# A change to a kernel

A Trainium2 kernel in Tile. Each change is traced through the code before it is run; then its result is given, and at the end why.

## The inputs

The reference program's inputs, by name, type and shape:

~~~text
L0_attn_x: float32 [8, 256, 128]
L0_attn_W_q: float32 [128, 128]
L0_attn_W_k: float32 [128, 128]
L0_attn_W_v: float32 [128, 128]
L0_ffn_Wr1: float32 [128, 64]
L0_ffn_br1: float32 [64]
L0_ffn_ln_scale: float32 [64]
L0_ffn_ln_bias: float32 [64]
L0_ffn_Wr2: float32 [64, 8]
L0_ffn_br2: float32 [8]
L0_ffn_W1: float32 [8, 128, 1024]
L0_ffn_b1: float32 [8, 1024]
L0_ffn_W2: float32 [8, 512, 128]
L0_ffn_b2: float32 [8, 128]
L1_attn_conv1_w: float32 [512, 1, 5]
L1_attn_conv1_b: float32 [512]
L1_attn_conv2_w: float32 [128, 4, 5]
L1_attn_conv2_b: float32 [128]
L1_attn_ln0_g: float32 [128]
L1_attn_ln0_b: float32 [128]
L1_attn_Wq: float32 [4, 128, 128]
L1_attn_bq: float32 [4, 128]
L1_attn_Wk: float32 [4, 128, 128]
L1_attn_bk: float32 [4, 128]
L1_attn_Wv: float32 [4, 128, 128]
L1_attn_bv: float32 [4, 128]
L1_attn_lnA_g: float32 [4, 128]
L1_attn_lnA_b: float32 [4, 128]
L1_attn_W1: float32 [128, 512]
L1_attn_b1: float32 [512]
L1_attn_W2: float32 [512, 128]
L1_attn_b2: float32 [128]
L1_attn_ln2_g: float32 [128]
L1_attn_ln2_b: float32 [128]
L1_ffn_w1_w: float32 [512, 128]
L1_ffn_w1_s: float32 [512]
L1_ffn_w2_w: float32 [512, 128]
L1_ffn_w2_s: float32 [512]
L1_ffn_h1_w: float32 [512, 512]
L1_ffn_h1_s: float32 [512]
L1_ffn_h2_w: float32 [512, 512]
L1_ffn_h2_s: float32 [512]
L1_ffn_w3_w: float32 [128, 512]
L1_ffn_w3_s: float32 [128]
~~~

## The kernel

This version passes the check below.

~~~python
from contextlib import ExitStack
import numpy as np
import concourse.bass as bass
import concourse.tile as tile
from concourse import mybir
from concourse._compat import with_exitstack
from concourse.masks import make_identity
F32 = mybir.dt.float32
I32 = mybir.dt.int32
AF = mybir.ActivationFunctionType
ALU = mybir.AluOpType
AX = mybir.AxisListType
PSUM = bass.MemoryType.PSUM
P = 128
B, N, D = 8, 256, 128
T = B * N
NB = 4
TB = T // NB
NT = TB // P
BB = TB // N
E, F = 8, 512
FC = F // P
R = 64
L, NH = 4, 16
HD = D // NH
J, KW = 4, 5
PADN = N + KW - 1
CG = 32
NG = D // CG
SHIFT = 0.21
K = 2
TS = 256
SH = TS // P
NTT = T // P
NX = (K * T + E * (TS - 1)) // TS
SLOTS = NX * TS
WP = {"w1": (0, 2 * F), "w2": (2 * F, 2 * F + FC * D)}
WP["b1"] = (WP["w2"][1], WP["w2"][1] + 2 * FC)
WP["b2"] = (WP["b1"][1], WP["b1"][1] + D)
WPACK = WP["b2"][1]
HALVES = np.concatenate([np.arange(0, D, 2), np.arange(1, D, 2)])
_COLS = [
    ("conv1_b", NG), ("conv2_b", 1),
    ("bq", L), ("bk", L), ("ln0_g", 1), ("ln0_b", 1), ("lnA_g", L), ("lnA_b", L), ("fb1", FC), ("fb2", 1), ("w1_s", FC), ("w2_s", FC), ("h1_s", FC), ("h2_s", FC), ("w3_s", 1),
]
_ROWS = [
    ("br1", R), ("br2", E), ("bv", L * D), ("ln2_g", D), ("ln2_b", D),
]
_TABS = [
    ("cosT", N), ("sinT", N), ("cos", NT * D), ("ssin", NT * D), ("rot", D), ("turned", 1), ("heads", D), ("head", NH), ("rev", E),
    ("before", P), ("iota", P), ("token", NTT), ("later", E * NTT), ("full", E * T // TS),
]
def _offsets(spec):
    at, found = 0, {}
    for name, n in spec:
        found[name] = (at, at + n)
        at += n
    return found, at
COLS, N_COLS = _offsets(_COLS)
ROWS, N_ROWS = _offsets(_ROWS)
TABS, N_TABS = _offsets(_TABS)
def _tables():
    inv = np.float32(1.0) / np.float32(10000.0) ** (np.arange(0, D, 2, dtype=np.float32) / np.float32(D))
    freqs = np.repeat(np.arange(N, dtype=np.float32)[:, None] * inv[None, :], 2, axis=-1).astype(np.float32)
    cos, sin = np.cos(freqs)[:, HALVES], np.sin(freqs)[:, HALVES]
    ssin = sin * np.where(np.arange(D) < D // 2, -1.0, 1.0).astype(np.float32)
    rot = np.zeros((D, D), np.float32)
    even = np.arange(D // 2)
    rot[even + D // 2, even] = -1.0
    rot[even, even + D // 2] = 1.0
    head = (HALVES[:, None] // HD == np.arange(NH)[None, :]).astype(np.float32)
    heads = np.repeat(head, HD, axis=1) / np.float32(N)
    def every(a):
        return np.tile(np.asarray(a, np.float32), (P, 1))
    def by_token(a):
        return np.tile(a.reshape(N // P, P, D).transpose(1, 0, 2).reshape(P, -1), (1, BB))
    parts = {
        "turned": SHIFT * rot.sum(axis=0)[:, None],
        "cosT": cos.T, "sinT": sin.T, "cos": by_token(cos), "ssin": by_token(ssin), "rot": rot, "heads": heads,
        "head": head / np.float32(N), "rev": every(np.arange(E, 0, -1)),
        "before": np.triu(np.ones((P, P)), 1), "iota": every(np.arange(P)),
        "token": np.arange(NTT)[None, :] * P + np.arange(P)[:, None],
        "later": every(np.tile(np.arange(NTT) > 0, E)), "full": every(np.tile(np.arange(T // TS) * TS / N, E)),
    }
    tabs = np.concatenate([parts[n] for n, _ in _TABS], axis=1).astype(np.float32)
    return np.ascontiguousarray(tabs)
@with_exitstack
def tile_network(ctx: ExitStack, tc: tile.TileContext, a: dict, out: bass.AP):
    nc = tc.nc
    const = ctx.enter_context(tc.tile_pool(name="const", bufs=1))
    stream = ctx.enter_context(tc.tile_pool(name="stream", bufs=12))
    feat = ctx.enter_context(tc.tile_pool(name="feat", bufs=7))
    hidp = ctx.enter_context(tc.tile_pool(name="hid", bufs=5))
    small = ctx.enter_context(tc.tile_pool(name="small", bufs=6))
    psp = ctx.enter_context(tc.tile_pool(name="ps", bufs=8, space=PSUM))
    first = ctx.enter_context(ExitStack())
    once = first.enter_context(tc.tile_pool(name="once", bufs=1))
    expp = first.enter_context(tc.tile_pool(name="experts", bufs=4))
    dram = ctx.enter_context(tc.tile_pool(name="dram", bufs=1, space=bass.MemoryType.DRAM))
    tmpp = first.enter_context(tc.tile_pool(name="tmp", bufs=10))
    def res():
        return stream.tile([P, NT, D], F32, tag="res", name="res")
    def featT():
        return feat.tile([P, TB], F32, tag="featT", name="featT")
    def hidden():
        return hidp.tile([P, J * BB * PADN], F32, tag="hid", name="hid")
    def tmp():
        return tmpp.tile([P, TB], F32, tag="tmp", name="tmp")
    def ps():
        return psp.tile([P, TB], F32, tag="ps", name="ps")
    def by_tile(ap, n=NT):
        return ap.rearrange("p (i d) -> p i d", i=n)
    def load(shape, src, tag, pool=const):
        t = pool.tile(shape, F32, tag=tag, name=tag)
        nc.gpsimd.dma_start(out=t, in_=src)
        return t
    def interleaved(chains, apart=0):
        chains = list(chains)
        results, going = [None] * len(chains), list(range(len(chains)))
        turn = 0
        while going:
            turn += 1
            for i in list(going):
                if turn <= i * apart:
                    continue
                try:
                    next(chains[i])
                except StopIteration as end:
                    results[i] = end.value
                    going.remove(i)
        return results
    ident = const.tile([P, P], F32, tag="ident", name="ident")
    make_identity(nc, ident)
    ones = const.tile([P, P], F32, tag="ones", name="ones")
    nc.gpsimd.memset(ones, 1.0 / N)
    shifts = const.tile([P, P], F32, tag="shifts", name="shifts")
    nc.gpsimd.memset(shifts, SHIFT)
    minus_half = const.tile([P, NT], F32, tag="minus_half", name="minus_half")
    nc.gpsimd.memset(minus_half, -0.5)
    xs = []
    for blk in range(NB):
        x = res()
        nc.sync.dma_start(
            out=x, in_=a["x"][blk * TB : (blk + 1) * TB, :].rearrange("(i p) d -> p i d", p=P)
        )
        xs.append(x)
    wqkv = load([P, 3 * D], a["wqkv"], "wqkv", once)
    wr1 = load([P, R], a["Wr1"], "wr1", once)
    wr2 = load([R, E], a["Wr2"], "wr2", once)
    lnr = load([R, 2], a["lnr"], "lnr", once)
    cols = load([P, N_COLS], a["cols"], "cols")
    rows = load([P, N_ROWS], a["rows"].partition_broadcast(P), "rows")
    tabs = load([P, N_TABS], a["tabs"], "tabs")
    wq = load([P, L, D], a["Wq"].rearrange("l d c -> d l c"), "wq")
    wk = load([P, L, D], a["Wk"].rearrange("l d c -> d l c"), "wk")
    wv = load([P, L, D], a["Wv"].rearrange("l d c -> d l c"), "wv")
    fw1 = load([P, F], a["fW1"], "fw1")
    fw2 = load([P, FC, D], a["fW2"].rearrange("(c p) d -> p c d", p=P), "fw2")
    g1 = load([P, F], a["w1T"], "g1")
    g2 = load([P, F], a["w2T"], "g2")
    gh1 = load([P, FC, F], a["h1T"].rearrange("(c p) o -> p c o", p=P), "gh1")
    gh2 = load([P, FC, F], a["h2T"].rearrange("(c p) o -> p c o", p=P), "gh2")
    g3 = load([P, FC, D], a["w3T"].rearrange("(c p) o -> p c o", p=P), "g3")
    def col(name, i=0):
        at = COLS[name][0] + i
        return cols[:, at : at + 1]
    def row(name, i=0, n=None):
        at, end = ROWS[name]
        n = n or end - at
        return rows[:, at + i * n : at + (i + 1) * n]
    def tab(name):
        return tabs[:, TABS[name][0] : TABS[name][1]]
    taps1 = load([P, KW, J * CG], a["taps1"].rearrange("p (k m) -> p k m", k=KW), "taps1")
    taps2 = load([P, NG, KW, CG], a["taps2"].rearrange("p (g k c) -> p g k c", g=NG, k=KW), "taps2")
    def rsqrt(src, n, op, scalar):
        v = small.tile([P, n], F32, tag=f"rs_v{n}", name="rs_v")
        nc.vector.tensor_scalar(v, src, scalar, None, op)
        half = small.tile([P, n], I32, tag=f"rs_i{n}", name="rs_i")
        nc.vector.tensor_single_scalar(half, v.bitcast(I32), 1, ALU.logical_shift_right)
        y = small.tile([P, n], F32, tag=f"rs_y{n}", name="rs_y")
        nc.vector.tensor_scalar(y.bitcast(I32), half, -1.0, float(0x5F3759DF), ALU.mult, ALU.add)
        nc.vector.tensor_scalar(v, v, -0.5, None, ALU.mult)
        t = small.tile([P, n], F32, tag=f"rs_t{n}", name="rs_t")
        for _ in range(3):
            nc.vector.tensor_mul(t, y, v)
            nc.vector.tensor_mul(t, t, y)
            nc.vector.scalar_tensor_tensor(y, t, 1.5, y, ALU.add, ALU.mult)
        return y
    def layernorm(dst, src, eps):
        width = src.shape[-1]
        stats = small.tile([P, NT, 6], F32, tag="stats", name="stats")
        mv = small.tile([P, NT, 2], F32, tag="mv", name="mv")
        for i in range(NT):
            nc.vector.bn_stats(stats[:, i, :], src[:, i, :])
            nc.vector.bn_aggr(mv[:, i, :], stats[:, i, :])
        rstd = rsqrt(mv[:, :, 1], NT, ALU.add, eps)
        for i in range(NT):
            nc.vector.tensor_scalar(
                dst[:, i, :], src[:, i, :], mv[:, i, 0:1], rstd[:, i : i + 1], ALU.subtract, ALU.mult
            )
    def normalised(dst, src, eps):
        mv = small.tile([P, NT, 2], F32, tag="mv", name="mv")
        stats = small.tile([P, NT, 6], F32, tag="stats", name="stats")
        for i in range(NT):
            nc.vector.bn_stats(stats[:, i, :], src[:, i, :])
            nc.vector.bn_aggr(mv[:, i, :], stats[:, i, :])
        rstd = small.tile([P, NT], F32, tag="rstd", name="rstd")
        nc.gpsimd.tensor_scalar_add(rstd, mv[:, :, 1], eps)
        nc.gpsimd.tensor_tensor(rstd, rstd, minus_half, ALU.pow)
        shift = small.tile([P, NT], F32, tag="shift", name="shift")
        nc.vector.scalar_tensor_tensor(shift, mv[:, :, 0], -1.0, rstd, ALU.mult, ALU.mult)
        for i in range(NT):
            nc.scalar.activation(
                dst[:, i, :], src[:, i, :], AF.Identity, bias=shift[:, i : i + 1], scale=rstd[:, i : i + 1]
            )
        return dst
    def transposed(src):
        p = ps()
        for i in range(NT):
            nc.tensor.transpose(p[:, i * P : (i + 1) * P], src[:, i, :], ident)
        return p
    def to_feat(src):
        p = transposed(src)
        t = featT()
        nc.scalar.copy(t, p)
        return t
    def scaled_feat(n, g, b):
        t = featT()
        nc.scalar.activation(t, transposed(n), AF.Identity, bias=b, scale=g)
        return t
    def to_tokens(srcT):
        p = ps()
        for i in range(NT):
            nc.tensor.transpose(p[:, i * P : (i + 1) * P], srcT[:, i * P : (i + 1) * P], ident)
        return by_tile(p)
    def dense(w, src, n_in=1):
        p = ps()
        for c in range(n_in):
            nc.tensor.matmul(p, lhsT=w(c), rhs=src(c), start=(c == 0), stop=(c == n_in - 1))
        return p
    def attention0(x):
        xT = to_feat(x)
        yield
        qkv = hidden()[:, : NT * 3 * D].rearrange("p (i s d) -> p i s d", i=NT, s=3)
        sums = small.tile([P, NT, 2], F32, tag="sums", name="sums")
        for i in range(NT):
            p = ps()
            nc.tensor.matmul(p[:, : 3 * D], lhsT=xT[:, i * P : (i + 1) * P], rhs=wqkv, start=True, stop=True)
            nc.scalar.copy(qkv[:, i].rearrange("p s d -> p (s d)"), p[:, : 3 * D])
        yield
        sq = once.tile([P, NT, 2, D], F32, tag="sq", name="sq", bufs=2)
        for i in range(NT):
            nc.vector.tensor_mul(sq[:, i], qkv[:, i, 0:2, :], qkv[:, i, 0:2, :])
        nc.vector.tensor_reduce(sums, sq, AX.X, ALU.add)
        rn = rsqrt(sums.rearrange("p i s -> p (i s)"), 2 * NT, ALU.max, 1e-24)
        yield
        kv = by_tile(tmp())
        for i in range(NT):
            nc.vector.scalar_tensor_tensor(
                kv[:, i, :], qkv[:, i, 1, :], rn[:, 2 * i + 1 : 2 * i + 2], qkv[:, i, 2, :], ALU.mult, ALU.mult
            )
        feats = ps()
        tiles = NT // BB
        for b in range(BB):
            for i in range(tiles):
                nc.tensor.matmul(
                    feats[:, b * D : (b + 1) * D], lhsT=ones, rhs=kv[:, b * tiles + i, :],
                    start=(i == 0), stop=(i == tiles - 1),
                )
        yield
        s = by_tile(tmp())
        for i in range(NT):
            b = i // tiles
            nc.vector.scalar_tensor_tensor(
                s[:, i, :], qkv[:, i, 0, :], rn[:, 2 * i : 2 * i + 1], feats[:, b * D : (b + 1) * D], ALU.mult, ALU.mult
            )
        nc.vector.tensor_add(s, s, x)
        y = res()
        layernorm(y, s, 1e-5)
        return y
    xs = interleaved(attention0(x) for x in xs)
    x1 = dram.tile([T, D], F32, tag="x1", name="x1")
    for blk in range(NB):
        nc.sync.dma_start(out=x1[blk * TB : (blk + 1) * TB, :].rearrange("(i p) d -> p i d", p=P), in_=xs[blk])
    logits = once.tile([P, NB * NT, E], F32, tag="logits", name="logits")
    xTs = [to_feat(x) for x in xs]
    def router(blk):
        p = ps()[:, : NT * R].rearrange("p (i r) -> p i r", i=NT)
        for i in range(NT):
            nc.tensor.matmul(p[:, i, :], lhsT=xTs[blk][:, i * P : (i + 1) * P], rhs=wr1, start=True, stop=True)
        h = tmp()[:, : NT * R].rearrange("p (i r) -> p i r", i=NT)
        nc.vector.tensor_add(h, p, row("br1").unsqueeze(1).to_broadcast([P, NT, R]))
        yield
        hn = tmp()[:, : NT * R].rearrange("p (i r) -> p i r", i=NT)
        layernorm(hn, h, 1e-6)
        yield
        pT = ps()
        for i in range(NT):
            nc.tensor.transpose(pT[:R, i * P : (i + 1) * P], hn[:, i, :], ident)
        hT = tmp()
        nc.scalar.activation(hT[:R, :], pT[:R, :], AF.Gelu_apprx_tanh, bias=lnr[:, 1:2], scale=lnr[:, 0:1])
        yield
        pl = ps()[:, : NT * E].rearrange("p (i e) -> p i e", i=NT)
        for i in range(NT):
            nc.tensor.matmul(pl[:, i, :], lhsT=hT[:R, i * P : (i + 1) * P], rhs=wr2, start=True, stop=True)
        nc.vector.tensor_add(
            logits[:, blk * NT : (blk + 1) * NT, :], pl, row("br2").unsqueeze(1).to_broadcast([P, NT, E])
        )
    interleaved(router(blk) for blk in range(NB))
    wide = [P, NTT, E]
    def every(name):
        return once.tile(wide, F32, tag=name, name=name)
    def each(name):
        return once.tile([P, NTT], F32, tag=name, name=name)
    def spread(v):
        return v.unsqueeze(2).to_broadcast(wide)
    probs, key, rest = every("probs"), every("key"), every("rest")
    tops = once.tile([P, K, NTT, E], F32, tag="tops", name="tops")
    top1, top2 = tops[:, 0], tops[:, 1]
    m0, km, den = each("m0"), each("km"), each("den")
    share = [const.tile([P, NTT], F32, tag=f"share{k}", name=f"share{k}") for k in range(K)]
    m1, m2 = share
    rev = tab("rev").unsqueeze(1).to_broadcast(wide)
    nc.vector.tensor_reduce(m0, logits, AX.X, ALU.max)
    nc.vector.tensor_sub(probs, logits, spread(m0))
    nc.scalar.activation(probs, probs, AF.Exp)
    nc.vector.tensor_reduce(den, probs, AX.X, ALU.add)
    nc.vector.reciprocal(den, den)
    nc.vector.tensor_mul(probs, probs, spread(den))
    def top(dst, best, src):
        nc.vector.tensor_reduce(best, src, AX.X, ALU.max)
        nc.vector.tensor_tensor(key, src, spread(best), ALU.is_equal)
        nc.vector.tensor_mul(key, key, rev)
        nc.vector.tensor_reduce(km, key, AX.X, ALU.max)
        nc.vector.tensor_tensor(dst, key, spread(km), ALU.is_equal)
    top(top1, m1, probs)
    nc.vector.scalar_tensor_tensor(rest, top1, -2.0, probs, ALU.mult, ALU.add)
    top(top2, m2, rest)
    taken = once.tile([P, E, NTT], F32, tag="taken", name="taken")
    nc.vector.tensor_add(taken, top1.rearrange("p i e -> p e i"), top2.rearrange("p i e -> p e i"))
    upto = once.tile([P, E, NTT], F32, tag="upto", name="upto")
    nc.vector.tensor_tensor_scan(
        upto.rearrange("p e i -> p (e i)"), tab("later"), taken.rearrange("p e i -> p (e i)"), 0.0, ALU.mult, ALU.add
    )
    per_lane = upto[:, :, NTT - 1]
    pc = ps()
    nc.tensor.matmul(pc[:, 0:E], lhsT=ones, rhs=per_lane, start=True, stop=True)
    nc.tensor.matmul(pc[:, E : 2 * E], lhsT=tab("before"), rhs=per_lane, start=True, stop=True)
    def few(name, n=E, dt=F32):
        return once.tile([P, n], dt, tag=name, name=name)
    over = once.tile([P, E, T // TS], F32, tag="over", name="over")
    nc.vector.tensor_tensor(
        over, tab("full").rearrange("p (e j) -> p e j", e=E), pc[:, 0:E].unsqueeze(2).to_broadcast([P, E, T // TS]), ALU.is_lt
    )
    ntile, end, base = few("ntile"), few("end"), few("base")
    nc.vector.tensor_reduce(ntile, over, AX.X, ALU.add)
    nc.vector.tensor_tensor_scan(end, tab("later")[:, 1:2].to_broadcast([P, E]), ntile, 0.0, ALU.mult, ALU.add)
    nc.vector.tensor_sub(base, end, ntile)
    nc.vector.tensor_scalar(base, base, float(TS), -1.0, ALU.mult, ALU.add)
    nc.vector.tensor_add(base, base, pc[:, E : 2 * E])
    nc.vector.tensor_add(upto, upto, base.unsqueeze(2).to_broadcast([P, E, NTT]))
    at = once.tile([P, K, NTT, E], F32, tag="at", name="at")
    nc.vector.tensor_mul(at, tops, upto.rearrange("p e i -> p i e").unsqueeze(1).to_broadcast([P, K, NTT, E]))
    slot = once.tile([P, K, NTT], F32, tag="slot", name="slot")
    nc.vector.tensor_reduce(slot, at, AX.X, ALU.add)
    slots = const.tile([P, K, NTT], I32, tag="slots", name="slots")
    nc.vector.tensor_copy(slots, slot)
    ended = once.tile([P, NX, E], F32, tag="ended", name="ended")
    nc.vector.tensor_tensor(
        ended, end.unsqueeze(1).to_broadcast([P, NX, E]), tab("iota")[:, :NX].unsqueeze(2).to_broadcast([P, NX, E]), ALU.is_le
    )
    owner, owners = few("owner", NX), few("owners", NX, I32)
    nc.vector.tensor_reduce(owner, ended, AX.X, ALU.add)
    nc.vector.tensor_scalar_min(owners, owner, float(E - 1))
    F16 = mybir.dt.float16
    KN = K * NTT
    NC = SLOTS // P
    lo, hi = few("lo", KN, I32), few("hi", KN, I32)
    flat = slots.rearrange("p k i -> p (k i)")
    nc.vector.tensor_single_scalar(lo, flat, P - 1, ALU.bitwise_and)
    nc.vector.tensor_single_scalar(hi, flat, P.bit_length() - 1, ALU.logical_shift_right)
    oh_lo = hidden()[:, : KN * P // 2].bitcast(F16).rearrange("p (n s) -> p n s", n=KN)
    oh_hi = once.tile([P, KN, NC], F16, tag="oh_hi", name="oh_hi")
    token = tab("token").unsqueeze(2)
    pt = ps()
    step = NTT // 2
    for c in range(0, KN, step):
        nc.vector.tensor_tensor(
            oh_hi[:, c : c + step], hi[:, c : c + step].unsqueeze(2).to_broadcast([P, step, NC]),
            tab("iota")[:, :NC].unsqueeze(1).to_broadcast([P, step, NC]), ALU.is_equal,
        )
        nc.vector.tensor_tensor(
            oh_lo[:, c : c + step], lo[:, c : c + step].unsqueeze(2).to_broadcast([P, step, P]),
            tab("iota").unsqueeze(1).to_broadcast([P, step, P]), ALU.is_equal,
        )
        i = c % NTT
        nc.gpsimd.tensor_mul(
            oh_hi[:, c : c + step], oh_hi[:, c : c + step], token[:, i : i + step].to_broadcast([P, step, NC])
        )
        for n in range(c, c + step):
            nc.tensor.matmul(pt[:, :NC], lhsT=oh_lo[:, n, :], rhs=oh_hi[:, n, :], start=(n == 0), stop=(n == KN - 1))
    source = const.tile([P, NC], I32, tag="source", name="source")
    nc.vector.tensor_copy(source, pt[:, :NC])
    nc.vector.tensor_add(den, m1, m2)
    nc.vector.reciprocal(den, den)
    nc.vector.tensor_mul(m1, m1, den)
    nc.vector.tensor_mul(m2, m2, den)
    ys = dram.tile([SLOTS, D], F32, tag="ys", name="ys")
    def fetch(t):
        e = nc.sync.value_load(owners[0:1, t : t + 1], min_val=0, max_val=E - 1)
        w = expp.tile([P, WPACK], F32, tag="w", name="w", bufs=3)
        nc.sync.dma_start(out=w, in_=a["experts"][bass.ds(e, 1)].rearrange("o p c -> (o p) c"))
        xg = expp.tile([P, SH, D], F32, tag="xg", name="xg")
        for j in range(SH):
            nc.gpsimd.indirect_dma_start(
                out=xg[:, j, :], out_offset=None, in_=x1,
                in_offset=bass.IndirectOffsetOnAxis(ap=source[:, t * SH + j : t * SH + j + 1], axis=0),
            )
        return w, xg
    def expert(t, w, xg):
        def part(name, at, n):
            return w[:, WP[name][0] + at : WP[name][0] + at + n]
        p = ps()
        for j in range(SH):
            nc.tensor.transpose(p[:, j * P : (j + 1) * P], xg[:, j, :], ident)
        xT = tmp()[:, :TS]
        nc.scalar.copy(xT, p[:, :TS])
        yield
        g = hidden()[:, : FC * TS].rearrange("p (c t) -> p c t", c=FC)
        for c in range(FC):
            p = ps()
            for half in (1, 0):
                nc.tensor.matmul(
                    p[:, half * TS : (half + 1) * TS], lhsT=part("w1", half * F + c * P, P), rhs=xT, start=True, stop=True
                )
            gl = tmp()[:, :TS]
            nc.scalar.activation(gl, p[:, TS : 2 * TS], AF.Gelu_apprx_tanh, bias=part("b1", FC + c, 1))
            nc.vector.scalar_tensor_tensor(g[:, c, :], p[:, :TS], part("b1", c, 1), gl, ALU.add, ALU.mult)
        yield
        p = ps()
        for j in range(SH):
            for c in range(FC):
                nc.tensor.matmul(
                    p[:, j * D : (j + 1) * D], lhsT=g[:, c, j * P : (j + 1) * P], rhs=part("w2", c * D, D),
                    start=(c == 0), stop=(c == FC - 1),
                )
        y = by_tile(tmp()[:, : SH * D], SH)
        nc.vector.tensor_add(
            y, p[:, : SH * D].rearrange("p (j d) -> p j d", j=SH), part("b2", 0, D).unsqueeze(1).to_broadcast([P, SH, D])
        )
        nc.sync.dma_start(out=ys[t * TS : (t + 1) * TS, :].rearrange("(j p) d -> p j d", p=P), in_=y)
    interleaved((expert(t, *fetch(t)) for t in range(NX)), apart=1)
    def finish_experts(blk):
        got = pairp.tile([P, NT, K, D], F32, tag="got", name="got")
        for i in range(NT):
            for k in range(K):
                nc.gpsimd.indirect_dma_start(
                    out=got[:, i, k, :], out_offset=None, in_=ys,
                    in_offset=bass.IndirectOffsetOnAxis(ap=slots[:, k, blk * NT + i : blk * NT + i + 1], axis=0),
                )
        s = by_tile(tmp())
        for i in range(NT):
            n = blk * NT + i
            nc.vector.scalar_tensor_tensor(s[:, i, :], got[:, i, 0, :], m1[:, n : n + 1], xs[blk][:, i, :], ALU.mult, ALU.add)
            nc.vector.scalar_tensor_tensor(s[:, i, :], got[:, i, 1, :], m2[:, n : n + 1], s[:, i, :], ALU.mult, ALU.add)
        yield
        y = normalised(res(), s, 1e-5)
        yield
        return y
    first.close()
    tmpp = ctx.enter_context(tc.tile_pool(name="tmp1", bufs=21))
    pairp = ctx.enter_context(tc.tile_pool(name="pairs", bufs=2))
    tiles = NT // BB
    per_batch = [P, BB, N]
    def by_batch(ap):
        return ap.rearrange("p (b n) -> p b n", b=BB)
    def conv(x):
        xp = tmpp.tile([P, BB, PADN], F32, tag="xp", name="xp", bufs=4)
        h1 = hidden().rearrange("p (g b n) -> p g b n", g=NG, b=BB)
        for t in (xp, h1):
            nc.vector.memset(t[..., 0:2], 0.0)
            nc.vector.memset(t[..., N + 2 : N + 4], 0.0)
        nc.scalar.copy(xp[:, :, 2 : N + 2], by_batch(transposed(x)))
        yield
        pg = [ps() for _ in range(NG)]
        for k in range(KW):
            for g in range(NG):
                rows = slice(g * CG, (g + 1) * CG)
                nc.tensor.matmul(
                    pg[g], lhsT=taps1[rows, k, :], rhs=xp[rows, :, k : k + N],
                    start=(k == 0), stop=(k == KW - 1), tile_position=(g * CG, 0),
                )
        for g in range(NG):
            nc.scalar.activation(h1[:, g, :, 2 : N + 2], by_batch(pg[g]), AF.Gelu, bias=col("conv1_b", g))
        yield
        p = ps()
        for k in range(KW):
            for g in range(NG):
                nc.tensor.matmul(
                    p[g * CG : (g + 1) * CG, :], lhsT=taps2[:, g, k, :], rhs=h1[:, g, :, k : k + N],
                    start=(k == 0), stop=(k == KW - 1), tile_position=(0, g * CG),
                )
        sT = tmp()
        nc.vector.scalar_tensor_tensor(by_batch(sT), by_batch(p), col("conv2_b"), xp[:, :, 2 : N + 2], ALU.add, ALU.add)
        yield
        n = normalised(by_tile(tmp()), to_tokens(sT), 1e-12)
        yield
        return scaled_feat(n, col("ln0_g"), col("ln0_b"))
    cosT = tab("cosT").unsqueeze(1).to_broadcast(per_batch)
    sinT = tab("sinT").unsqueeze(1).to_broadcast(per_batch)
    HD2 = D // 2
    def linear_attention(l, hT):
        pk = dense(lambda _: wk[:, l, :], lambda _: hT)
        kT = tmp()
        ksum = small.tile([P, BB], F32, tag="ksum", name="ksum")
        for b in range(BB):
            at = slice(b * N, (b + 1) * N)
            nc.scalar.activation(kT[:, at], pk[:, at], AF.Gelu, bias=col("bk", l), accum_out=ksum[:, b : b + 1])
        pv = ps()
        for i in range(NT):
            nc.tensor.matmul(
                pv[:, i * D : (i + 1) * D], lhsT=hT[:, i * P : (i + 1) * P], rhs=wv[:, l, :], start=True, stop=True
            )
        v = by_tile(tmp())
        nc.vector.tensor_add(v, by_tile(pv), row("bv", l, D).unsqueeze(1).to_broadcast([P, NT, D]))
        q = tmp()
        nc.scalar.activation(q, dense(lambda _: wq[:, l, :], lambda _: hT), AF.Gelu, bias=col("bq", l))
        means = small.tile([P, BB, NH], F32, tag="means", name="means")
        nc.vector.scalar_tensor_tensor(
            means, ksum.unsqueeze(2).to_broadcast([P, BB, NH]), SHIFT * N,
            tab("head").unsqueeze(1).to_broadcast([P, BB, NH]), ALU.add, ALU.mult,
        )
        yield
        kp = by_tile(ps())
        for i in range(NT):
            nc.tensor.transpose(kp[:, i, :], kT[:, i * P : (i + 1) * P], ident)
        kr, ks = by_tile(tmp()), by_tile(tmp())
        nc.vector.scalar_tensor_tensor(kr, kp, SHIFT, by_tile(tab("cos")), ALU.add, ALU.mult)
        for mine, other in ((slice(0, HD2), slice(HD2, D)), (slice(HD2, D), slice(0, HD2))):
            nc.vector.scalar_tensor_tensor(
                ks[:, :, mine], kp[:, :, other], SHIFT, by_tile(tab("ssin"))[:, :, mine], ALU.add, ALU.mult
            )
        nc.vector.tensor_add(kr, kr, ks)
        yield
        qr, qs = tmp(), tmp()
        pq = dense(lambda _: tab("rot"), lambda _: q)
        nc.vector.scalar_tensor_tensor(by_batch(qr), by_batch(q), SHIFT, cosT, ALU.add, ALU.mult)
        nc.vector.scalar_tensor_tensor(by_batch(qs), by_batch(pq), tab("turned"), sinT, ALU.add, ALU.mult)
        nc.vector.tensor_add(qr, qr, qs)
        pkv = ps()
        for b in range(BB):
            for i in range(tiles):
                t = b * tiles + i
                nc.tensor.matmul(
                    pkv[:, b * D : (b + 1) * D], lhsT=kr[:, t, :], rhs=v[:, t, :], start=(i == 0), stop=(i == tiles - 1)
                )
        kvh = tmpp.tile([P, BB, D], F32, tag="kvh", name="kvh", bufs=4)
        nc.vector.tensor_mul(
            kvh, pkv[:, : BB * D].rearrange("p (b d) -> p b d", b=BB),
            tab("heads").unsqueeze(1).to_broadcast([P, BB, D]),
        )
        pd, pr, po = ps(), ps(), ps()
        nc.tensor.matmul(
            pd[:, : NT * NH], lhsT=shifts, rhs=means.unsqueeze(2).to_broadcast([P, BB, tiles, NH]), start=True, stop=False
        )
        for i in range(NT):
            nc.tensor.matmul(
                pd[:, i * NH : (i + 1) * NH], lhsT=q[:, i * P : (i + 1) * P], rhs=means[:, i // tiles, :],
                start=False, stop=(i == NT - 1),
            )
        z = small.tile([P, NT * NH], F32, tag="z", name="z")
        nc.vector.tensor_scalar_add(z, pd[:, : NT * NH], 1e-6)
        nc.vector.reciprocal(z, z)
        yield
        for i in range(NT):
            nc.tensor.matmul(
                po[:, i * P : (i + 1) * P], lhsT=qr[:, i * P : (i + 1) * P], rhs=kvh[:, i // tiles, :],
                start=True, stop=True,
            )
        s = tmp()
        nc.vector.tensor_mul(
            s.rearrange("p (h d) -> p h d", d=HD), po.rearrange("p (h d) -> p h d", d=HD),
            z.unsqueeze(2).to_broadcast([P, NT * NH, HD]),
        )
        for i in range(NT):
            nc.tensor.transpose(pr[:, i * P : (i + 1) * P], hT[:, i * P : (i + 1) * P], ident)
        nc.vector.tensor_add(s, pr, s)
        yield
        s = by_tile(s)
        n = normalised(s, s, 1e-12)
        yield
        return scaled_feat(n, col("lnA_g", l), col("lnA_b", l))
    def ffn(hT, x):
        f = hidden()[:, : FC * TB].rearrange("p (c t) -> p c t", c=FC)
        for c in range(FC):
            p = dense(lambda _: fw1[:, c * P : (c + 1) * P], lambda _: hT)
            nc.scalar.activation(f[:, c, :], p, AF.Gelu, bias=col("fb1", c))
        xb = by_tile(tmp())
        nc.gpsimd.tensor_add(xb, x, row("ln2_b").unsqueeze(1).to_broadcast([P, NT, D]))
        yield
        p = dense(lambda c: fw2[:, c, :], lambda c: f[:, c, :], FC)
        sT = tmp()
        nc.vector.scalar_tensor_tensor(sT, p, col("fb2"), hT, ALU.add, ALU.add)
        yield
        n = normalised(by_tile(tmp()), to_tokens(sT), 1e-12)
        nc.vector.tensor_mul(n, n, row("ln2_g").unsqueeze(1).to_broadcast([P, NT, D]))
        nc.vector.tensor_add(n, n, xb)
        yield
        n = normalised(n, n, 1e-5)
        yield
        return to_feat(n)
    def gated(xT):
        h = hidden()[:, : FC * TB].rearrange("p (c t) -> p c t", c=FC)
        for c in range(FC):
            p1 = dense(lambda _: g1[:, c * P : (c + 1) * P], lambda _: xT)
            p2 = dense(lambda _: g2[:, c * P : (c + 1) * P], lambda _: xT)
            t = tmp()
            nc.scalar.activation(t, p1, AF.Silu, scale=col("w1_s", c))
            nc.vector.scalar_tensor_tensor(h[:, c, :], p2, col("w2_s", c), t, ALU.mult, ALU.mult)
        return h
    def deeper(h, w, scale):
        o = hidden()[:, : FC * TB].rearrange("p (c t) -> p c t", c=FC)
        for c in range(FC):
            p = dense(lambda i: w[:, i, c * P : (c + 1) * P], lambda i: h[:, i, :], FC)
            nc.scalar.activation(o[:, c, :], p, AF.Gelu, scale=col(scale, c))
        return o
    def last(blk, xT):
        h = gated(xT)
        h = deeper(h, gh1, "h1_s")
        h = deeper(h, gh2, "h2_s")
        sT = tmp()
        nc.vector.scalar_tensor_tensor(
            sT, dense(lambda c: g3[:, c, :], lambda c: h[:, c, :], FC), col("w3_s"), xT, ALU.mult, ALU.add
        )
        y = normalised(res(), to_tokens(sT), 1e-5)
        nc.sync.dma_start(
            out=out[blk * TB : (blk + 1) * TB, :].rearrange("(i p) d -> p i d", p=P), in_=y
        )
    def rest_of_block(blk):
        x = yield from finish_experts(blk)
        hT = yield from conv(x)
        yield
        for l in range(L):
            hT = yield from linear_attention(l, hT)
            yield
        xT = yield from ffn(hT, x)
        last(blk, xT)
    interleaved((rest_of_block(blk) for blk in range(NB)), apart=1)
def _laid_out(v):
    def by_col(x):
        return x.reshape(-1, P).T
    def by_group(x):
        return np.moveaxis(x, (2, 1), (0, 1)).reshape(P, -1)
    cols = {
        "conv1_b": by_group(v["L1_attn_conv1_b"].reshape(NG, CG, J)),
        "conv2_b": v["L1_attn_conv2_b"].reshape(P, 1),
        "bq": by_col(v["L1_attn_bq"][:, HALVES]), "bk": by_col(v["L1_attn_bk"][:, HALVES]),
        "ln0_g": by_col(v["L1_attn_ln0_g"]), "ln0_b": by_col(v["L1_attn_ln0_b"]),
        "lnA_g": by_col(v["L1_attn_lnA_g"]), "lnA_b": by_col(v["L1_attn_lnA_b"]),
        "fb1": by_col(v["L1_attn_b1"]), "fb2": by_col(v["L1_attn_b2"]),
        "w1_s": by_col(v["L1_ffn_w1_s"]), "w2_s": by_col(v["L1_ffn_w2_s"]), "h1_s": by_col(v["L1_ffn_h1_s"]),
        "h2_s": by_col(v["L1_ffn_h2_s"]), "w3_s": by_col(v["L1_ffn_w3_s"]),
    }
    experts = np.concatenate(
        [
            v["L0_ffn_W1"],
            v["L0_ffn_W2"].reshape(E, FC, P, D).transpose(0, 2, 1, 3).reshape(E, P, FC * D),
            v["L0_ffn_b1"].reshape(E, 2 * FC, P).transpose(0, 2, 1),
            np.repeat(v["L0_ffn_b2"][:, None, :], P, axis=1),
        ],
        axis=2,
    )
    rows = {
        "br1": v["L0_ffn_br1"], "br2": v["L0_ffn_br2"], "bv": v["L1_attn_bv"],
        "ln2_g": v["L1_attn_ln2_g"], "ln2_b": v["L1_attn_ln2_b"],
    }
    c = np.arange(CG)
    taps1 = np.zeros((NG, CG, KW, J, CG), np.float32)
    taps1[:, c, :, :, c] = v["L1_attn_conv1_w"].reshape(NG, CG, J, KW).transpose(1, 0, 3, 2)
    taps2 = np.zeros((J, CG, NG, KW, CG), np.float32)
    taps2[:, c, :, :, c] = v["L1_attn_conv2_w"].reshape(NG, CG, J, KW).transpose(1, 2, 0, 3)
    return {
        "taps1": taps1.reshape(P, -1), "taps2": taps2.reshape(P, -1),
        "x": v["L0_attn_x"].reshape(T, D),
        "wqkv": np.concatenate([v["L0_attn_W_q"].T, v["L0_attn_W_k"].T, v["L0_attn_W_v"].T], axis=1),
        "Wr1": v["L0_ffn_Wr1"], "Wr2": v["L0_ffn_Wr2"],
        "lnr": np.stack([v["L0_ffn_ln_scale"], v["L0_ffn_ln_bias"]], axis=1),
        "cols": np.concatenate([cols[n] for n, _ in _COLS], axis=1),
        "rows": np.concatenate([rows[n].reshape(-1) for n, _ in _ROWS]),
        "tabs": _tables(), "experts": experts,
        "Wq": v["L1_attn_Wq"][:, :, HALVES], "Wk": v["L1_attn_Wk"][:, :, HALVES], "Wv": v["L1_attn_Wv"],
        "fW1": v["L1_attn_W1"], "fW2": v["L1_attn_W2"],
        "w1T": v["L1_ffn_w1_w"].T, "w2T": v["L1_ffn_w2_w"].T, "h1T": v["L1_ffn_h1_w"].T,
        "h2T": v["L1_ffn_h2_w"].T, "w3T": v["L1_ffn_w3_w"].T,
    }
def kernel(**inputs):
    import concourse.bacc as _bacc
    from concourse.bass_utils import run_bass_kernel_spmd as _run
    nc = _bacc.Bacc("TRN2", target_bir_lowering=False, num_devices=1)
    arrays, aps = {}, {}
    for name, x in _laid_out({n: np.asarray(x) for n, x in inputs.items()}).items():
        x = np.ascontiguousarray(x)
        arrays[f"in_{name}_dram"] = x
        aps[name] = nc.dram_tensor(f"in_{name}_dram", x.shape, mybir.dt.from_np(x.dtype), kind="ExternalInput").ap()
    out = nc.dram_tensor("out_0_dram", (T, D), F32, kind="ExternalOutput").ap()
    with tile.TileContext(nc) as tc:
        tile_network(tc, aps, out)
    r = _run(nc, [arrays], core_ids=[0])
    return r.results[0]["out_0_dram"].reshape(B, N, D)
~~~

## The check

Each version is built for the chip and then run in the instruction-level simulator with its race detector on. The run must end, and the outputs must be finite and agree with the reference within bounds. A version can fail by a data race, a semaphore race, a deadlock, NaN or inf, wrong values, a read of memory that it has not written, or a refusal by the build. The simulator fills memory that was never written with NaN and refuses most reads of bytes that still belong to an earlier tile. Tile gives a tile its slot at its first write; tiles of one tag take their slots in the order in which the code first writes them, while other ready work may be reordered; a deadlock over slots is found when the kernel is built. The race detector takes semaphore waits and drains, with what follows from them, as order. Queue order serves between TensorE's matmuls and transposes, except in the row-tile case below; on another engine it does not order a compute instruction's write after an earlier compute instruction's read, whatever the distance. It also counts as data races, when nothing orders them, two engines on one PSUM bank and 32-partition quadrant, reads included; two matmuls from different row tiles of one tiling mode into one bank and quadrant; and two Pool instructions in which different Q7 cores both read or both write the same 16 partitions, the cores being counted from each operand's start partition. A wait on an engine's compute instruction covers its earlier compute instructions. Most reads of SBUF or PSUM bytes last written under another tensor's name are refused, padding included.

## Change 1, to the kernel above

~~~diff
--- before.py
+++ after.py
@@ -48,7 +48,7 @@
 ]
 _TABS = [
     ("cosT", N), ("sinT", N), ("cos", NT * D), ("ssin", NT * D), ("rot", D), ("turned", 1), ("heads", D), ("head", NH), ("rev", E),
-    ("before", P), ("iota", P), ("token", NTT), ("later", E * NTT), ("full", E * T // TS),
+    ("before", P), ("iota", P), ("token", K * NTT), ("spare", SLOTS // P), ("later", E * NTT), ("full", E * T // TS),
 ]
 def _offsets(spec):
     at, found = 0, {}
@@ -79,7 +79,8 @@
         "cosT": cos.T, "sinT": sin.T, "cos": by_token(cos), "ssin": by_token(ssin), "rot": rot, "heads": heads,
         "head": head / np.float32(N), "rev": every(np.arange(E, 0, -1)),
         "before": np.triu(np.ones((P, P)), 1), "iota": every(np.arange(P)),
-        "token": np.arange(NTT)[None, :] * P + np.arange(P)[:, None],
+        "token": np.concatenate([s * (np.arange(NTT)[None, :] * P + np.arange(P)[:, None] + 1) for s in (1, -1)], axis=1),
+        "spare": K * T + np.arange(SLOTS).reshape(-1, P).T,
         "later": every(np.tile(np.arange(NTT) > 0, E)), "full": every(np.tile(np.arange(T // TS) * TS / N, E)),
     }
     tabs = np.concatenate([parts[n] for n, _ in _TABS], axis=1).astype(np.float32)
@@ -393,19 +394,28 @@
             oh_lo[:, c : c + step], lo[:, c : c + step].unsqueeze(2).to_broadcast([P, step, P]),
             tab("iota").unsqueeze(1).to_broadcast([P, step, P]), ALU.is_equal,
         )
-        i = c % NTT
         nc.gpsimd.tensor_mul(
-            oh_hi[:, c : c + step], oh_hi[:, c : c + step], token[:, i : i + step].to_broadcast([P, step, NC])
+            oh_hi[:, c : c + step], oh_hi[:, c : c + step], token[:, c : c + step].to_broadcast([P, step, NC])
         )
         for n in range(c, c + step):
             nc.tensor.matmul(pt[:, :NC], lhsT=oh_lo[:, n, :], rhs=oh_hi[:, n, :], start=(n == 0), stop=(n == KN - 1))
     source = const.tile([P, NC], I32, tag="source", name="source")
-    nc.vector.tensor_copy(source, pt[:, :NC])
+    size = few("size", NC)
+    nc.vector.tensor_scalar(size, pt[:, :NC], -1.0, -1.0, ALU.mult, ALU.add)
+    nc.vector.scalar_tensor_tensor(size, pt[:, :NC], 1.0, size, ALU.subtract, ALU.max)
+    nc.vector.tensor_scalar_max(source, size, 0.0)
+    kth, spare = few("kth", NC), few("spare", NC)
+    nc.vector.tensor_scalar(kth, pt[:, :NC], 0.0, float(T), ALU.is_lt, ALU.mult)
+    nc.vector.scalar_tensor_tensor(spare, pt[:, :NC], 0.0, tab("spare"), ALU.is_equal, ALU.mult)
+    nc.vector.tensor_add(kth, kth, spare)
+    dest = const.tile([P, NC], I32, tag="dest", name="dest")
+    nc.vector.tensor_add(dest, kth, source)
     nc.vector.tensor_add(den, m1, m2)
     nc.vector.reciprocal(den, den)
     nc.vector.tensor_mul(m1, m1, den)
     nc.vector.tensor_mul(m2, m2, den)
-    ys = dram.tile([SLOTS, D], F32, tag="ys", name="ys")
+    ys = dram.tile([K * T + SLOTS, D], F32, tag="ys", name="ys")
+    scattered = []
     def fetch(t):
         e = nc.sync.value_load(owners[0:1, t : t + 1], min_val=0, max_val=E - 1)
         w = expp.tile([P, WPACK], F32, tag="w", name="w", bufs=3)
@@ -448,16 +458,20 @@
         nc.vector.tensor_add(
             y, p[:, : SH * D].rearrange("p (j d) -> p j d", j=SH), part("b2", 0, D).unsqueeze(1).to_broadcast([P, SH, D])
         )
-        nc.sync.dma_start(out=ys[t * TS : (t + 1) * TS, :].rearrange("(j p) d -> p j d", p=P), in_=y)
+        for j in range(SH):
+            put = nc.gpsimd.indirect_dma_start(
+                out=ys, out_offset=bass.IndirectOffsetOnAxis(ap=dest[:, t * SH + j : t * SH + j + 1], axis=0),
+                in_=y[:, j, :], in_offset=None,
+            )
+            for other in scattered:
+                tc.declare_no_dep(put.ins, other.ins, reason="disjoint rows")
+            scattered.append(put)
     interleaved((expert(t, *fetch(t)) for t in range(NX)), apart=1)
     def finish_experts(blk):
         got = pairp.tile([P, NT, K, D], F32, tag="got", name="got")
-        for i in range(NT):
-            for k in range(K):
-                nc.gpsimd.indirect_dma_start(
-                    out=got[:, i, k, :], out_offset=None, in_=ys,
-                    in_offset=bass.IndirectOffsetOnAxis(ap=slots[:, k, blk * NT + i : blk * NT + i + 1], axis=0),
-                )
+        for k in range(K):
+            at = k * T + blk * TB
+            nc.sync.dma_start(out=got[:, :, k, :], in_=ys[at : at + TB, :].rearrange("(i p) d -> p i d", p=P))
         s = by_tile(tmp())
         for i in range(NT):
             n = blk * NT + i
~~~

### Trace

1. Hunks in diff order.
   - `_TABS`: `token` grows from NTT to `K * NTT` columns, and `spare` gets `SLOTS // P` columns.
   - `_tables`: `token` becomes +(id+1) and −(id+1); `spare` holds `K * T + slot`.
   - Dispatch: the Pool multiply indexes `token` by `c` instead of `c % NTT`. `source` is decoded from `pt` by three Vector operations. New tiles are `size`, `kth` and `spare` (pool `once`) and `dest` (pool `const`). `ys` grows to `K * T + SLOTS` rows.
   - `expert`: the sync store becomes `SH` Pool scatters through `dest`, with `tc.declare_no_dep` between every pair.
   - `finish_experts`: eight gathers through `slots` become two plain sync loads.

2. Constants. T = 2048, K = 2, E = 8, TS = 256. NX = (4096 + 2040)//256 = 23, SLOTS = 5888, NC = 46, NTT = 16, KN = 32, step = 8, SH = 2. `K`, `SLOTS` and `P` are defined above `_TABS`. The `token` concatenation is [128, 32]. `np.arange(5888).reshape(-1, 128).T` is [128, 46], equal to the declared width. Every other table is reached by name through `TABS`, so shifted offsets follow.

3. Are the encoded ids exact in F16? `oh_hi` is F16 and now carries up to ±2048, where the old maximum was 2047. F16 has 11 significant bits, so every integer up to 2048 is exact. The product is 0 or ±(id+1). Each slot is claimed by at most one (token, k), so each sum in `pt` has at most one nonzero term, accumulated in fp32. Closed.

4. Does the sign match k? `flat = slots.rearrange("p k i -> p (k i)")`, so n = k·16 + i. Trips: c = 0 and 8 use `token[:, 0:16]`, the positive half, for k = 0. Trips c = 16 and 24 use `token[:, 16:32]`, the negative half, for k = 1. The last slice ends at 32, the table's width. The unsqueezed slice is [P, 8, 1], broadcast to [P, 8, 46]. Closed.

5. Decode by hand.
   - pt = 1 (token 0, k = 0): `size` = −2; max(0, −2) = 0; `source` = 0; `kth` = 0; `spare` = 0; `dest` = 0.
   - pt = −2048 (token 2047, k = 1): `size` = 2047; max(−2049, 2047) = 2047; `kth` = 2048; `dest` = 4095.
   - pt = 0 (empty slot): `size` = −1; max(−1, −1) = −1; `source` = 0; `kth` = 0 plus 4096 + slot; `dest` = 4096 + slot.

   The largest spare destination is 4096 + 5887 = 9983, and `ys` has 9984 rows. In bounds.

6. Operand legality. Each new instruction on `pt` has one PSUM tensor input; the second tensor, where present, is `size` or `tab("spare")` in SBUF. The Trainium skill (PSUM page) allows VectorE at most one PSUM tensor input, so this holds. Outputs are SBUF. `tensor_add(dest, kth, source)` mixes F32 and I32; the Trainium skill (VectorE page) gives fp32 computation, exact below 2^24, and values stay below 9984. `size` is written by its first instruction before the in-place one reads it. `kth` and `spare` are both written before the add. The `pt` matmuls end with `stop` at n = 31, and all reads come from one engine of one Tile tile, so no other engine enters its bank in between.

7. Space. Growth per partition is 62·4 = 248 bytes in `tabs`, 3 × 184 in `once` and 184 in `dest`, about 1 KiB with padding. In the first phase the larger pools are roughly 53 KB const, 24.6 stream, 14.3 feat, 41.6 hid, 5.4 small, 20 once, 24.2 experts and 20.5 tmp: about 204 KB of 213 KB. About 9 KB remains, so the growth fits. The new `few` tags clash with no existing tag in `once`, and `dest` with none in `const`.

8. Which slot data goes where? Tile t, half j: `xg[:, j, :]` is gathered with `source` column 2t + j, and its result `y[:, j, :]` is scattered with the same column of `dest`. Column 0 serves t = 0, column 23 is t = 11, j = 1, and column 45 is t = 22, j = 1. The transposes and the second matmul keep j and the partition in place, so row p belongs to slot column·128 + p. Closed.

9. Are the rows unique? A real slot maps to k·2048 + token, and each pair owns one slot. Empty slots map to distinct rows from 4096 on. So no index repeats within one DMA, which the Trainium skill (DMA page) requires of a scatter, nor between DMAs. The 46 scatters touch pairwise disjoint bytes. The reason given to `declare_no_dep` is therefore true: removing write-after-write edges loses no needed order among them.

10. Are all bytes read by `finish_experts` written? Rows 0..4095 are the union over both k of all 2048 tokens, each claimed exactly once. Loads take rows k·2048 + blk·512 onward, up to 3584 + 511 = 4095. The view `(i p) d -> p i d` puts row at + i·128 + p into `got[p, i, k]`, token (4·blk + i)·128 + p, the token that `m1[:, n]`, `m2[:, n]` and `xs[blk]` weight. Spare rows are never read.

11. Do the loads wait for all 46 scatters? Each scatter is traced with `out=ys`, the whole tensor, and each load reads a part of it, so each pair conflicts for Tile's access tracking. `declare_no_dep` names only put against put, never a put against a load. If tracking kept only the newest writer of `ys`, dropping the put-to-put edges would leave older scatters without an edge to the loads. Nothing printed shows such pruning, and nothing printed shows how that call treats retained history. This stays open as the main risk. The same holds for whether the detector takes a scatter's footprint by its rows; by actual rows there is no overlap.

12. Deadlock? `interleaved` lists all 23 fetches before the first `expert` step, as before. The tags `w`, `xg`, `tmp` and `hid` have the same first-write order. The `y` slot is now freed by two Pool scatters. These need only `y`, `dest` and the Pool queue, while a gather for a later `xg` waits on transposes of an earlier tile. That transpose never needs the scatter of its own tile, and Tile emits a gather only once its slot is free, other ready work passing it. No cycle is formed. `got` keeps two buffers and is filled by two loads instead of eight.

13. Remaining accesses. `y` is read by SWDGE while its slot may be wanted again; the release depends on both scatters as accessors. `slots` is still written and still read through `flat`, so nothing dangles. Each scatter has an SBUF source of 128 partitions × 512 contiguous bytes and an I32 [P, 1] index written in full by `tensor_add`.

14. Weighing. Arithmetic, bounds, coverage, space and slots all close. The riskiest new access is the plain load of `ys` after 46 mutually unordered scatters. The forecast is a pass, with a data race on `ys` as the most likely way to be wrong.

Verdict before the run: it passes the check (chance of passing: 66 in 100).

### Result

The version passed the check. It also gave the right result on a Trainium2 chip.

## Why change 1 passed

A near version failed with a data race:

~~~text
RaceCondition: Single-core race (core 0)
WRITE(ys_874) without proper synchronization with prior op WRITE(ys_874) that updates DMASW3_49 to 80, but this WRITE only waited on DMASW3_49 >= 64. Both are SDMA packets (numbered per (queue, engine) ring, over the whole run, in the order their producers registered them): prior is packet #35 on SWDGE queue 0 (qPoolDynamic) engine 1; current is packet #36 on SWDGE queue 0 (qPoolDynamic) engine 1: same ring (engine 1), but no packet from #35 up to (not including) #36 carries DMB or WB, and a bit on the later packet itself orders nothing before it. Remedy: DMB or WB on the earlier packet (or on [cut]
[cut]
~~~

From that version to this one:

~~~diff
--- before.py
+++ after.py
@@ -49,5 +49,5 @@
 _TABS = [
     ("cosT", N), ("sinT", N), ("cos", NT * D), ("ssin", NT * D), ("rot", D), ("turned", 1), ("heads", D), ("head", NH), ("rev", E),
-    ("before", P), ("iota", P), ("token", K * NTT), ("spare", 1), ("later", E * NTT), ("full", E * T // TS),
+    ("before", P), ("iota", P), ("token", K * NTT), ("spare", SLOTS // P), ("later", E * NTT), ("full", E * T // TS),
 ]
 def _offsets(spec):
@@ -81,5 +81,5 @@
         "before": np.triu(np.ones((P, P)), 1), "iota": every(np.arange(P)),
         "token": np.concatenate([s * (np.arange(NTT)[None, :] * P + np.arange(P)[:, None] + 1) for s in (1, -1)], axis=1),
-        "spare": K * T + np.arange(P)[:, None],
+        "spare": K * T + np.arange(SLOTS).reshape(-1, P).T,
         "later": every(np.tile(np.arange(NTT) > 0, E)), "full": every(np.tile(np.arange(T // TS) * TS / N, E)),
     }
@@ -407,5 +407,5 @@
     kth, spare = few("kth", NC), few("spare", NC)
     nc.vector.tensor_scalar(kth, pt[:, :NC], 0.0, float(T), ALU.is_lt, ALU.mult)
-    nc.vector.tensor_scalar(spare, pt[:, :NC], 0.0, tab("spare"), ALU.is_equal, ALU.mult)
+    nc.vector.scalar_tensor_tensor(spare, pt[:, :NC], 0.0, tab("spare"), ALU.is_equal, ALU.mult)
     nc.vector.tensor_add(kth, kth, spare)
     dest = const.tile([P, NC], I32, tag="dest", name="dest")
@@ -415,5 +415,5 @@
     nc.vector.tensor_mul(m1, m1, den)
     nc.vector.tensor_mul(m2, m2, den)
-    ys = dram.tile([K * T + P, D], F32, tag="ys", name="ys")
+    ys = dram.tile([K * T + SLOTS, D], F32, tag="ys", name="ys")
     scattered = []
     def fetch(t):
~~~

The version holds because no two scatters write the same row of `ys`, so the edges removed by `tc.declare_no_dep(put.ins, other.ins, reason="disjoint rows")` were not needed. The place where this could most easily break is the empty slots. Of 5888 slots only 4096 hold a (token, k) pair, so 1792 are padding, and each still writes a row.

`"spare": K * T + np.arange(SLOTS).reshape(-1, P).T` gives padding slot s the row 4096 + s, its own, and `ys` has `K * T + SLOTS` = 9984 rows to hold them. In the near version `K * T + np.arange(P)[:, None]` gave every padding slot in partition p the row 4096 + p, whatever its column. Padding slots of one partition in different columns then met in one row, while the declaration had removed the order.

The message reports that: WRITE(ys_874) against WRITE(ys_874), two SWDGE packets on one ring, the second waiting only for 64 where 80 was needed. The message names no row, but real slots own one row each in both versions, and the diff changes only the rows of padding slots.

The rule comes from the message and the Trainium skill's DMA page: two DMAs on one queue that write the same bytes are not ordered without a completion wait.

The simulator and chip passes are of this version; the near version on a chip is not run.

The trace in hindsight. Step 9 decided it: real slots own one row each and empty slots get distinct rows from 4096 on, so the declared independence is true. Step 5 supplies the numbers, 4096 + 5887 = 9983 within 9984 rows.

The totals in step 7 are estimates, and the build accepted the space.

Step 11 rested on how the builder keeps its access history, which is not printed, and left that open. The pass settles for the checker that the two loads are ordered after the scatters and that disjoint rows count as no overlap. Step 12 argued partly from unprinted scheduling; the build found no deadlock.

To carry over. When scatters into one DRAM tensor are declared independent, check that every index is distinct across all of them, including the rows given to padding slots, and that the tensor has room for those rows.
